# A change to a kernel

A Trainium2 kernel in raw Bass. Each change is traced through the code before it is run; then its result is given, and at the end why.

## The inputs

The reference program's inputs, by name, type and shape:

~~~text
x: float32 [12500, 48]
src: int32 [200000]
dst: int32 [200000]
edge_attr_16: float32 [200000, 16]
edge_weight: float32 [200000]
L1_gnn_W1: float32 [112, 128]
L1_gnn_b1: float32 [128]
L1_gnn_W2: float32 [128, 128]
L1_gnn_b2: float32 [128]
L1_gnn_W3: float32 [128, 48]
L1_gnn_b3: float32 [48]
L2_gnn_W: float32 [48, 48]
L2_gnn_b: float32 [48]
L3_gnn_W: float32 [48, 48]
L3_gnn_b: float32 [48]
L3_gnn_gamma: float32 [48]
L3_gnn_beta: float32 [48]
~~~

## The kernel

This version passes the check below. Parts that the changes do not touch are left out, as marked.

~~~python
from contextlib import ExitStack
import concourse.bass as bass
from concourse import mybir
P = 128
TILES = 8
SLOTS = 4
GROUP = P * TILES
WIN = 2 * P
F32 = mybir.dt.float32
BF16 = mybir.dt.bfloat16
FP8 = mybir.dt.float8e4
I32 = mybir.dt.int32
ALU = mybir.AluOpType
ACT = mybir.ActivationFunctionType
AX = mybir.AxisListType.X
HOPS = 10
START = 4
HC2 = 64
ALPHA = 0.1
EPS = 1e-5
CAP = 32
QB4 = P // CAP
NSRC = (18, 16, 16, 16, 16, 16)
NTILE = (18, 16, 16, 16, 16, 17)
OVR = 1
def build(nc, x, src, dst, edge_attr, edge_weight, W1, b1, W2, b2, W3, b3, L2_W, L2_b,
          L3_W, L3_b, gamma, beta, out):
    N, D = x.shape
    E = src.shape[0]
    DE = edge_attr.shape[1]
    H = W2.shape[0]
    KS = D + DE
    NB = -(-N // P)
    NFULL = N // P
    NREST = N - NFULL * P
    GFULL = E // GROUP
    EREST = E - GFULL * GROUP
    TP = EREST // TILES
    NG = -(-E // GROUP)
    NG += -NG % SLOTS
    WINDOWS = -(-NB // 2)
    HALF = TILES // 2
    HC = H + 1
    assert EREST % TILES == 0 and sum(NSRC) == NB and NB % 7 == 0
    NGRP = -(-NB // QB4)
    NSB = NB + 1
    SLOTW = NGRP * NSB
    NBATCH = len(NSRC)
    FIRST_TILE = [sum(NTILE[:b]) for b in range(NBATCH)]
    G_COLS = [n * P // 4 for n in NSRC]
    BATCH_COLS = [g + n * P // 2 for g, n in zip(G_COLS, NTILE)]
    BATCH_AT = [sum(BATCH_COLS[:b]) for b in range(NBATCH)]
    ROW_COLS = sum(BATCH_COLS)
    KEYS = 2 * NB
    ctx = ExitStack()
    with ctx:
# ... lines 57 to 73 left out
        dst_f = sb("dst_f", [P, NG + SLOTS, TILES])
# ... lines 75 to 78 left out
        far = sb("far", [P, 1])
        base = sb("base", [P, NG + 1])
# ... lines 81 to 95 left out
        A_TMP = (NB + 1) * HC
# ... lines 97 to 102 left out
        def part(at, n, dt=F32):
# ... lines 104 to 114 left out
        dloc = sb("dloc", [P, SLOTS, TILES])
# ... lines 116 to 121 left out
        iota_b = sb("iota_b", [P, WIN], BF16)
        row_i = sb("row_i", [P, 1], I32)
        row = sb("row", [P, 1])
        ident = sb("ident", [P, P])
        ones = sb("ones", [P, P])
        banks = pb("banks", [P, 8, 512])
        ps = [banks[:, 2 * i:2 * i + 2, :] for i in range(3)]
        psT, ps1, ps2 = ps[1][:, 0, :], ps[1][:, 1, :], ps[2][:, 0, :]
# ... lines 130 to 191 left out
                def link(ins):
                    n[0] += 1
                    ins.then_inc(i_step, 1)
                    dve.wait_ge(i_step, n[0])
# ... lines 196 to 263 left out
        W1_s = sb("W1_s", [P, H])
# ... lines 265 to 268 left out
        W2_s = sb("W2_s", [H, H])
        W3_s = sb("W3_s", [H, D])
# ... lines 271 to 273 left out
        b1_c = sb("b1_c", [H, 1])
        b2_c = sb("b2_c", [H, 1])
# ... lines 276 to 332 left out
                def link(ins):
                    n[0] += 1
                    ins.then_inc(k_step, 1)
                    dve.wait_ge(k_step, n[0])
# ... lines 337 to 349 left out
        with nc.Block() as block:
            ranks = [banks[:, 2 * u:2 * u + 2, :] for u in range(2)]
            totals = [banks[:, 4 + u, 0:KEYS] for u in range(2)]
# ... lines 353 to 390 left out
            def _(dve):
# ... lines 392 to 399 left out
                def turn(t, last):
                    for j in range(4):
                        g, u, h = t * 2 + j // 2, j % 2, j // 2
                        n = t * 4 + j
                        dve.wait_ge(read_out, n + 2)
                        if j < 2 or not last:
                            make_hot(t * 2 + (j + 2) // 2, (j + 2) % 4)
                        dve.wait_ge(ranked, n + (START + 1))
                        for k in range(HALF):
                            m = nc.vector.tensor_tensor_reduce(out=picked_rank[:, k, :], in0=ranks[u][:, k // 2, k % 2 * KEYS:(k % 2 + 1) * KEYS],
                                                               in1=by_key[:, j, k, :], scale=1.0, scalar=0.0, op0=ALU.mult, op1=ALU.add,
                                                               accum_out=rank_now[:, h, u * HALF + k:u * HALF + k + 1])
                        m.then_inc(read_out, 1)
                        if u:
                            dve.wait_ge(read_out, n + 3)
                            nc.vector.tensor_copy(rk[:, bass.ds(g, 1), :].rearrange("p a k -> p (a k)"), rank_now[:, h, :]).then_inc(rank_kept, 1)
# ... lines 416 to 434 left out
                def link(ins):
                    n[0] += 1
                    ins.then_inc(k_step, 1)
                    dve.wait_ge(k_step, n[0])
# ... lines 439 to 501 left out
        def aggregate_block(weighted):
            TG = SLOTS
            turns = NG // TG
            idx_ready, hot_ready, gathered, summed = (slot_sems(f"agg_{n}") for n in ("idx", "onehot", "gathered", "summed"))
            step, window, taken, added, scaled, high, rest, middle, parts_ready = (
                sem(f"agg_{n}") for n in ("step", "window", "slot_taken", "added", "scaled", "high", "rest", "middle", "parts"))
            nstep = 2 if weighted else 1
            with nc.Block() as block:
                def at(t, j):
                    return t * TG + j, j % SLOTS, t * (TG // SLOTS) + j // SLOTS
# ... lines 512 to 548 left out
                def _(dve):
# ... lines 550 to 555 left out
                    def make_onehots(t, j):
                        l, u, n = at(t, j)
                        g = l
                        dve.wait_ge(summed[u], n + 1)
                        nc.vector.tensor_scalar(dloc[:, u, :], dst_f[:, bass.ds(g, 1), :].rearrange("p a k -> p (a k)"),
                                                base[:, bass.ds(g, 1)], None, ALU.subtract).then_inc(step, 1)
                        if weighted:
                            nc.vector.tensor_copy(wl[:, u, :], wgt[:, bass.ds(g, 1), :].rearrange("p a k -> p (a k)")).then_inc(step, 1)
                        dve.wait_ge(step, (l + 1) * nstep)
                        onehots(onehot_b[:, u, :, :], dloc[:, u, :]).then_inc(hot_ready[u], 1)
                    def add_sums(t, j):
                        l, u, n = at(t, j)
                        blk = dve.value_load(base_blk[0:1, bass.ds(l, 1)], min_val=0, max_val=NB - 1)
                        here = acc[:, bass.ds(blk * D, 2 * D)].rearrange("p (a f) -> p a f", a=2)
# ... lines 570 to 611 left out
        def count_sources():
            keys = onehot_b[:, 0, :, 0:2 * P].rearrange("p k (a e) -> p k a e", a=2)
            held, local = stage()
            shown, counted, step = (local(f"count_{n}") for n in ("shown", "counted", "step"))
# ... lines 616 to 667 left out
        def place_slots():
# ... lines 669 to 677 left out
            tile_hot, row_hot, valued, summed, placed = (local(f"place_{n}") for n in ("tile_hot", "row_hot", "valued", "summed", "placed"))
            with nc.Block() as block:
# ... lines 680 to 696 left out
                def _(dve):
                    def make_rows(g, u):
                        dve.wait_ge(valued, g + 1)
                        dve.wait_ge(valued_a, g + 1)
                        nc.vector.tensor_tensor(by_row[u], rows_rep, row_keys[:, bass.ds(g, 1), :].broadcast_to([P, 2 * CAP, TILES]), ALU.is_equal).then_inc(row_hot, 1)
                    def make_values(g, u):
                        shape = [P, HALF, 2, 2 * CAP]
                        dve.wait_ge(row_hot, g + 1)
                        dve.wait_ge(summed, g + 1)
# ... lines 706 to 708 left out
                    def make_tiles(g, u):
                        shape = [P, TILES, NSB]
                        dve.wait_ge(summed, g + 1)
                        nc.vector.tensor_tensor(by_tile[u], iota[:, 0:NSB].unsqueeze(1).broadcast_to(shape),
                                                src_tile[:, bass.ds(g, 1), :].rearrange("p a k -> p (a k)").unsqueeze(2).broadcast_to(shape),
                                                ALU.is_equal).then_inc(tile_hot, 1)
                    def add_slots(g, u):
                        blk = dve.value_load(base_blk[0:1, bass.ds(g, 1)], min_val=0, max_val=NB - 1)
                        here = slots[:, bass.ds(blk * NSB, NSB)]
                        dve.wait_ge(summed, g + 3)
                        dve.wait_ge(placed, g + 3)
                        nc.vector.tensor_tensor(here, here, banks[:, u, 0:NSB], ALU.add).then_inc(placed, 1)
# ... lines 721 to 725 left out
                    nc.vector.tensor_copy(rows_rep, iota_b[:, 0:2 * CAP].unsqueeze(2).broadcast_to([P, 2 * CAP, TILES])).then_inc(prepared, 1)
                    nc.vector.tensor_copy(row_keys, slot_row).then_inc(prepared, 1)
                    dve.wait_ge(prepared, 2)
                    def turn(g, u, more):
                        if more:
                            make_rows(g + 2, u)
                        add_slots(g, u)
                        if more:
                            make_values(g + 2, u)
                            make_tiles(g + 2, u)
# ... lines 736 to 745 left out
                def _(pe):
                    pe.sem_inc(summed, 2)
                    with pe.Fori(0, NG // 2) as t:
                        for u in range(2):
# ... lines 750 to 757 left out
                            m.then_inc(summed, 1)
# ... lines 759 to 765 left out
            with nc.Block() as block:
                def move(eng, v):
                    n = 0
                    for q in range(QB4):
                        rows = slice(q * CAP, (q + 1) * CAP)
# ... lines 771 to 792 left out
                    def link(ins):
                        n[0] += 1
                        ins.then_inc(d_step, 1)
                        dve.wait_ge(d_step, n[0])
# ... lines 797 to 828 left out
            ACT_B = NBATCH - 1
            ACT_TILES = slice(FIRST_TILE[ACT_B], FIRST_TILE[ACT_B] + NTILE[ACT_B])
            neg_key = part(28700, NTILE[ACT_B])
            far = part(23800, NTILE[ACT_B] * P // 2, BF16)
# ... lines 833 to 843 left out
            with nc.Block() as block:
                @block.vector
                def _(dve):
                    nc.vector.memset(degrees, 0.0).then_inc(deg_zero, 1)
                    with dve.Fori(0, NGRP) as d:
                        for b in range(NBATCH):
                            at = bass.ds(d * NSB + FIRST_TILE[b], NTILE[b])
# ... lines 851 to 853 left out
                            by_tile_inner(src_tiles(b), lo_b[:, at]).then_inc(src_hot, 1)
                            if b != ACT_B:
                                dve.wait_ge(sent[b], d * 16 + 16)
                                by_tile_outer(s_part(b), dst_b[:, at]).then_inc(s_hot, 1)
# ... lines 858 to 860 left out
                def _(pe):
# ... lines 862 to 864 left out
                    with pe.Fori(0, NGRP) as d:
                        for b in range(NBATCH):
                            pe.wait_ge(src_hot, d * NBATCH + (b + 1))
                            pe.wait_ge(g_kept, d * NBATCH + (b + 1))
                            for i in range(NSRC[b]):
                                s = FIRST_TILE[b] + i
                                nc.tensor.matmul(degrees[:, s:s + 1], src_tiles(b)[:, :, i], ones_b[:, 0:1], start=False, stop=True,
                                                 skip_group_check=True)
# ... lines 873 to 878 left out
                def _(act):
                    act.sem_inc(s_hot_a, 1)
                    with act.Fori(0, NGRP) as d:
# ... lines 882 to 900 left out
                        nc.scalar.activation(s_part(ACT_B), far, ACT.Relu, bias=1.0, scale=-1.0).then_inc(s_hot_a, 1)
# ... lines 902 to 935 left out
        def spmm(x_raw, frm, again):
# ... lines 937 to 946 left out
            with nc.Block() as block:
# ... lines 948 to 970 left out
                def _(act):
                    if again:
                        for c in range(XCH):
                            nc.scalar.copy(x_raw[:, chunk(c)], accD_raw[:, chunk(c)]).then_inc(x_taken, 1)
                    def copy_sums(d):
# ... lines 976 to 978 left out
                        nc.scalar.copy(group_sums[:, :].rearrange("p (q f) -> p q f", q=QB4), banks[:, 4:8, 0:3 * D]).then_inc(evac, 1)
                    def turn(d, first):
                        for b in range(NBATCH):
                            n = d * NBATCH + b
                            act.wait_ge(s_done, n + 1)
                            act.sem_inc(top_seen, 1)
                            for h in range(H_SPLIT):
                                tiles, bank = bank_tiles(b, h)
                                if NTILE[b] > NSRC[b] and h == H_SPLIT - 1:
                                    act.wait_ge(ov_done, d + (1 + OVR))
                                    act.sem_inc(top_seen, 1)
                                act.wait_ge(m_done, n * H_SPLIT + (h + 1))
                                m = nc.scalar.copy(as_bank(mp_b[:, b % 3, 0, tiles, :, 1]), bank)
                                if H_SPLIT == 1 and NTILE[b] > NSRC[b]:
                                    m = nc.scalar.copy(mp_b[:, b % 3, 0, NSRC[b], :, 1], banks[:, 2 * (b % 2) + 1, NSRC[b] // 2 * D:(NSRC[b] // 2 + 1) * D])
                                m.then_inc(top_done, 1)
                                if b == 1 and h == COPY_AFTER and not first:
                                    copy_sums(d)
# ... lines 997 to 1001 left out
                def _(pool):
                    def add_up(d, c):
                        here = accD_raw[:, bass.ds((d - 1) * (QB4 * D), QB4 * D)].rearrange("p (q f) -> p q f", q=QB4)
# ... lines 1005 to 1009 left out
                        nc.gpsimd.tensor_tensor(here, here if c else start, sums[:, :, c, :], ALU.add).then_inc(added_up, 1)
                    pool.sem_inc(added_up, 3)
                    pool.sem_inc(ov_done, OVR)
                    def turn(t, first):
                        for i in range(OVR):
                            for b in range(NBATCH):
                                n = t * (OVR * NBATCH) + (i * NBATCH + b)
                                pool.wait_ge(r_done, n * H_SPLIT + 3 * H_SPLIT)
                                nc.gpsimd.tensor_tensor(mp[:, b % 3, 2, 0:NTILE[b], :], mp[:, b % 3, 1, 0:NTILE[b], :],
                                                        mp_b[:, b % 3, 1, 0:NTILE[b], :, 1], ALU.subtract).then_inc(lo_done, 1)
                                if b == (2 if first else 0):
                                    if again and first:
                                        pool.wait_ge(x_stored, 16)
                                    pool.wait_ge(ov_done, t * OVR + (i + 1))
                                    nc.gpsimd.tensor_copy(idx_now[:, i:i + 1], idx_ov[:, bass.ds(t * OVR + i, 1)]).then_inc(ov_picked, 1)
                                    pool.wait_ge(ov_picked, t * OVR + (i + 1))
                                    pool.sem_inc(ov_seen, 1)
                                    pool.indirect_dma_start(
                                        out=ov_rows[:, i, :], out_offset=None, in_=table,
                                        in_offset=bass.IndirectOffsetOnAxis(ap=idx_now[:, i:i + 1], axis=0),
                                    ).then_inc(ov_in[i], 16)
                                if b >= 3 and not first:
                                    add_up(t * OVR + i, b - 3)
# ... lines 1033 to 1036 left out
                def _(dve):
                    def split_x(c):
                        if again:
                            dve.wait_ge(x_taken, c + 1)
                        nc.vector.tensor_tensor(x_rest[:, chunk(c)], x_raw[:, chunk(c)], x_split[:, chunk(c), 1], ALU.subtract).then_inc(x_resting, 1)
                        dve.wait_ge(x_resting, c + 1)
                        nc.vector.tensor_tensor(x_low[:, chunk(c)], x_rest[:, chunk(c)], rest_split[:, chunk(c), 1], ALU.subtract).then_inc(x_ready, 1)
# ... lines 1044 to 1046 left out
                    def turn(t, first):
                        for i in range(OVR):
                            d = t * OVR + i
                            for b in range(NBATCH):
# ... lines 1051 to 1053 left out
                                at = d * NSB + FIRST_TILE[b]
# ... lines 1055 to 1081 left out
                    here, start = (v[:, last].rearrange("p (q f) -> p q f", q=QB4) for v in (accD_raw, frm))
                    for c in range(3):
                        nc.vector.tensor_tensor(here, here if c else start, banks[:, 4:8, c * D:(c + 1) * D], ALU.add).then_inc(last_added, 1)
                        dve.wait_ge(last_added, c + 1)
                @block.tensor
                def _(pe):
                    def gather(d, b):
# ... lines 1089 to 1091 left out
                        hot = ring[b][:, 0:G_COLS[b]].bitcast(FP8)
# ... lines 1093 to 1102 left out
                    def scatter(d, b):
# ... lines 1104 to 1107 left out
                        hot = ring[b][:, G_COLS[b]:BATCH_COLS[b]].bitcast(BF16)
                        for i in range(NTILE[b]):
                            for q in range(QB4):
                                rows = slice(q * CAP, (q + 1) * CAP)
# ... lines 1112 to 1166 left out
        def layernorm(x, y, to):
            step, sq, rt = sem("ln_step"), sem("ln_squared"), sem("ln_root")
            with nc.Block() as block:
                @block.vector
                def _(dve):
                    n = [0]
                    def link(ins):
                        n[0] += 1
                        ins.then_inc(step, 1)
                        dve.wait_ge(step, n[0])
                    wide = [P, NB, D]
                    link(nc.vector.tensor_tensor(to, x, y, ALU.add))
                    link(nc.vector.tensor_reduce(s1[:, :], to, AX, ALU.add))
                    link(nc.vector.tensor_scalar(s1[:, :], s1[:, :], 1.0 / D, None, ALU.mult))
                    link(nc.vector.tensor_tensor(to, to, s1[:, :].unsqueeze(2).broadcast_to(wide), ALU.subtract))
                    dve.wait_ge(sq, 1)
                    link(nc.vector.tensor_reduce(s2[:, :], tmp[:, :, :], AX, ALU.add))
# ... lines 1184 to 1186 left out
                    link(nc.vector.tensor_tensor(to, to, s2[:, :].unsqueeze(2).broadcast_to(wide), ALU.mult))
                @block.scalar
                def _(act):
                    act.wait_ge(step, 4)
                    nc.scalar.activation(tmp[:, :, :], to, ACT.Square).then_inc(sq, 1)
                    act.wait_ge(step, 6)
                    nc.scalar.activation(s1[:, :], s2[:, :], ACT.Sqrt).then_inc(rt, 1)
            clear([step, sq, rt])
# ... lines 1195 to 1198 left out
                @block.sync
                def _(sp):
                    sp.dma_start(table_v, frm).then_inc(s, 16)
                    sp.wait_ge(s, 16)
                @block.scalar
                def _(act):
                    act.dma_start(in_order.rearrange("(b p) f -> p b f", p=P), xc_raw[:, 0:(NB + 1) * D].rearrange("p (b f) -> p b f", f=D)).then_inc(r, 16)
                    act.wait_ge(r, 16)
            clear([s, r])
        def store_table(frm):
            s = sem("table_stored_again")
            with nc.Block() as block:
                @block.sync
                def _(sp):
                    sp.dma_start(table_v, frm).then_inc(s, 16)
                    sp.wait_ge(s, 16)
            clear([s])
        store_both(xc[:, :, :])
# ... lines 1217 to 1259 stand in the diff
        def live(q):
            return not isinstance(q, int) or 0 <= q < 2 * NG
        def half_steps(eng, step, looped, last):
# ... lines 1263 to 1272 stand in the diff
        with nc.Block() as block:
            @block.vector
            def _(dve):
                nc.vector.memset(sweep0[:, :], 0.0)
                nc.vector.memset(f01_raw[:, AT:HT], 0.0)
        with nc.Fori(0, sweeps1):
            with nc.Block() as block:
                @block.sync
                def _(sp):
                    def load_dst(g, u, p, free):
                        when(sp, hotT_ready, free)
                        sp.dma_start(dst_rows[:, u, 0:p * TILES],
                                     dst[bass.ds(g * GROUP, p * TILES)].rearrange("(a e) -> a e", a=1).broadcast_to([P, p * TILES])).then_inc(dst_in[u], 16)
                    def load_xwin(g, u, free):
                        at = sp.value_load(first_at[0:1, bass.ds(g, 1)], min_val=0, max_val=NB * P - 1)
                        when(sp, transposed, free)
                        sp.dma_start(xwin[:, u, :], in_order[bass.ds(at, P), :]).then_inc(xwin_in[u], 16)
                    def load_attr(g, u, p, free):
# ... lines 1291 to 1298 left out
                    with sp.Fori(0, NT - 2) as t:
                        for u in range(SLOTS):
                            g = t * SLOTS + (SLOTS + u)
                            load_dst(g, u, P, t * QT + (2 * u + 2))
                            load_xwin(g, u, t * QT + (2 * u + 2 + FREE))
                            load_attr(g, u, P, t * SLOTS + (SLOTS + u + 1))
                    for u in range(SLOTS):
                        g = (NT - 1) * SLOTS + u
                        at, p = (g, P) if g < GFULL else (g, TP) if g == GFULL and TP else (0, P if GFULL else TP)
                        load_dst(at, u, p, 2 * g - 6)
                        load_xwin(g, u, 2 * g - 6 + FREE)
                        load_attr(at, u, p, g + 1)
                @block.gpsimd
                def _(pool):
                    with pool.Fori(0, NT) as t:
                        for u in range(SLOTS):
                            pool.wait_ge(idx_ready[u], t + 1)
                            pool.wait_ge(transposed, t * QT + (2 * u + 2))
                            pool.sem_inc(taken, 1)
                            for k in range(TILES):
                                pool.indirect_dma_start(
                                    out=rows[:, u, k, 0:D], out_offset=None, in_=table,
                                    in_offset=bass.IndirectOffsetOnAxis(ap=idx[:, u, k:k + 1], axis=0),
                                ).then_inc(gathered[u], 16)
                @block.scalar
                def _(act):
                    def set_indices(g, u):
                        nc.scalar.copy(idx[:, u, :], src_i[:, bass.ds(g, 1), :].rearrange("p a k -> p (a k)")).then_inc(idx_ready[u], 1)
# ... lines 1327 to 1356 stand in the diff
                    def link(ins):
# ... lines 1358 to 1364 stand in the diff
                    link(nc.vector.tensor_scalar(first_w, first0[:, :], sweep0[:, 0:1], None, ALU.add))
                    link(nc.vector.tensor_copy(first_at[0:1, :], first_w[0:1, :]))
                    link(nc.vector.tensor_scalar(row_w, first_w, row[:, 0:1], None, ALU.add))
# ... lines 1368 to 1376 stand in the diff
                        when(dve, dst_in[u], t * 16 + 16)
                        when(dve, transposed, q + (FREE - 1))
# ... lines 1379 to 1441 stand in the diff
                                pe.wait_ge(gathered[u], t * (16 * TILES) + 16 * TILES)
# ... lines 1443 to 1467 stand in the diff
        def node_linear(width, frm, weight, to):
            stage = work[:, 0:CH * width].rearrange("p (c f) -> p c f", c=CH)
            stageT = [work[0:width, 1024 + v * CH * P:1024 + (v + 1) * CH * P] for v in range(2)]
            carried, carried_pe = sem("linear_carried"), sem("linear_carried_pe")
            staged, turned, kept, mapped, placed = (sem(f"linear_{n}") for n in ("staged", "turned", "kept", "mapped", "placed"))
            F = min(CH, 4)
            def turns(eng, turn):
                if TURNS > 2:
                    with eng.Fori(0, TURNS // 2 - 1) as h:
                        turn(h * 2, 0, True)
                        turn(h * 2 + 1, 1, True)
                turn(TURNS - 2, 0, True)
                turn(TURNS - 1, 1, False)
            with nc.Block() as block:
                @block.vector
                def _(dve):
                    def turn(c, v, more):
                        if more:
                            dve.wait_ge(turned, c + 1)
                            dve.sem_inc(carried, 1)
                            nc.vector.tensor_copy(stage, frm((c + 1) * CH, CH)).then_inc(staged, 1)
                        dve.wait_ge(mapped, c + 3)
                        dve.sem_inc(carried, 1)
                        nc.vector.tensor_copy(to(c * CH, CH), ps[0][:, v, 0:CH * D].rearrange("p (c f) -> p c f", c=CH)).then_inc(placed, 1)
                    nc.vector.tensor_copy(stage, frm(0, CH)).then_inc(staged, 1)
                    turns(dve, turn)
                @block.tensor
                def _(pe):
                    def transposes(v):
                        pe.sem_inc(carried_pe, 1)
                        for b in range(CH):
                            m = nc.tensor.transpose(ps[1 + v][0:width, b // 4, b % 4 * P:(b % 4 + 1) * P], stage[:, b, :], ident[:, :])
                        m.then_inc(turned, 1)
                    def turn(c, v, more):
                        if more:
                            pe.wait_ge(staged, c + 2)
                            pe.wait_ge(kept, c + 1)
                            transposes(1 - v)
                        pe.wait_ge(kept, c + 2)
                        pe.wait_ge(placed, c + 1)
                        for b in range(CH):
                            m = nc.tensor.matmul(ps[0][:, v, b * D:(b + 1) * D], stageT[v][:, b * P:(b + 1) * P], weight[:, :], start=True, stop=True)
                        m.then_inc(mapped, 1)
                    pe.sem_inc(placed, 2)
                    pe.sem_inc(kept, 1)
                    pe.sem_inc(mapped, 2)
                    pe.wait_ge(staged, 1)
                    transposes(0)
                    turns(pe, turn)
                @block.scalar
                def _(act):
                    def turn(c, v, more):
                        act.wait_ge(turned, c + 1)
                        act.wait_ge(mapped, c + 1)
                        m = nc.scalar.copy(stageT[v][:, 0:F * P], ps[1 + v][0:width, 0, 0:F * P])
                        if CH > F:
                            m = nc.scalar.copy(stageT[v][:, F * P:CH * P], ps[1 + v][0:width, 1, 0:(CH - F) * P])
                        m.then_inc(kept, 1)
                    turns(act, turn)
            clear([staged, turned, kept, mapped, placed, carried, carried_pe])
        wide = [P, NB, D]
        def steps(body):
            step, asked, rooted = sem("steps_step"), sem("steps_asked"), sem("steps_rooted")
            roots = []
            with nc.Block() as block:
                @block.vector
                def _(dve):
                    n = [0]
                    def link(ins):
                        n[0] += 1
                        ins.then_inc(step, 1)
                        dve.wait_ge(step, n[0])
# ... lines 1540 to 1546 left out
                def _(act):
                    for i, (at, v) in enumerate(roots):
                        act.wait_ge(asked, i + 1)
                        act.wait_ge(step, at)
# ... lines 1551 to 1657 left out
~~~

## The check

Each version is built for the chip and then run in the instruction-level simulator with its race detector on. The run must end, and the outputs must be finite and agree with the reference within bounds. A version can fail by a data race, a semaphore race, a deadlock, NaN or inf, wrong values, a read of memory that it has not written, or a refusal by the build. The simulator fills memory that was never written with NaN and refuses most reads of bytes that still belong to an earlier tile.

## Change 1, to the kernel above

~~~diff
--- before.py
+++ after.py
@@ -1217,43 +1217,53 @@
         HQ = HALF * P
         HD = D + 1
         P3 = 3 * HD
+        NPARTS = 4
         assert KS == HC2
         AT = SLOTS * TILES * KS
         HT = AT + SLOTS * TILES * DE
         rows = f01_raw[:, 0:AT].rearrange("p (u k f) -> p u k f", u=SLOTS, k=TILES)
         attr = f01_raw[:, AT:HT].rearrange("p (u k f) -> p u k f", u=SLOTS, k=TILES)
         assert HT <= NGRP * QB4 * D
-        l1_at = [A_TMP]
+        l1_at = [(NB + 1) * HD + 13]
         def l1_part(n, dt=F32):
             l1_at[0] += n
             assert l1_at[0] <= A_END
             return part(l1_at[0] - n, n, dt)
-        hot = l1_part(SLOTS * TILES * WIN // 2, BF16).rearrange("p (u k n) -> p u k n", u=SLOTS, k=TILES)
+        hot = l1_part(SLOTS * TILES * P // 2, BF16).rearrange("p (u k n) -> p u k n", u=SLOTS, k=TILES)
         hotT = l1_part(2 * HQ).rearrange("p (q e) -> p q e", q=2)
         rowsT = l1_part(2 * HQ).rearrange("p (q e) -> p q e", q=2)
         h1T = l1_part(2 * HQ).rearrange("p (q e) -> p q e", q=2)
-        h2T = l1_part(2 * HQ).rearrange("p (q e) -> p q e", q=2)
-        parts = l1_part(HALF * P3, BF16).rearrange("p (q k f) -> p q k f", q=2, k=HALF)
-        rest = l1_part(2 * HALF * D).rearrange("p (q k f) -> p q k f", q=2, k=HALF)
-        gsum = l1_part(2 * HD).rearrange("p (a f) -> p a f", a=2)
+        h2T = l1_part(4 * HQ).rearrange("p (q e) -> p q e", q=4)
+        parts = l1_part(NPARTS * TILES * P3 // 2, BF16).rearrange("p (q k f) -> p q k f", q=NPARTS, k=TILES)
+        rest = l1_part(2 * TILES * D).rearrange("p (q k f) -> p q k f", q=2, k=TILES)
+        gsum = l1_part(HD)
+        gsplit = l1_part(2 * HD).rearrange("p (a f) -> p a f", a=2)
+        side = l1_part(2 * (NG + 1)).rearrange("p (g a) -> p g a", a=2)
         dst_rows = l1_part(SLOTS * GROUP).bitcast(I32).rearrange("p (u e) -> p u e", u=SLOTS)
         xwin = l1_part(SLOTS * D).rearrange("p (u f) -> p u f", u=SLOTS)
         keys = l1_part(NG * TILES).rearrange("p (g k) -> p g k", k=TILES)
         beyond = l1_part(NG * TILES).rearrange("p (g k) -> p g k", k=TILES)
+        off_w = l1_part(NG * TILES).rearrange("p (g k) -> p g k", k=TILES)
+        dst_mod = beyond.bitcast(I32)
         first_w = l1_part(NG + 1)
         row_w = l1_part(NG + 1)
         first_at = l1_part(NG + 1).bitcast(I32)
-        psM = banks[:, 5, 0:HALF * D].rearrange("p (k f) -> p k f", k=HALF)
-        totals = [banks[:, 0:2, 0:P3], banks[:, 6:8, 0:P3]]
+        psT2 = [banks[:, v, :] for v in range(2)]
+        ps12 = [banks[:, 2 + v, :] for v in range(2)]
+        ps22 = [banks[:, 4 + v, :] for v in range(2)]
+        psM = banks[:, 6, 0:TILES * D].rearrange("p (k f) -> p k f", k=TILES)
+        totals = banks[:, 7, 0:P3]
+        L_LIN1, L_LIN2, L_MAP, L_HOT, L_SUM, L_DONE = 2, 4, 7, 8, 10, 11
         gathered, attr_in, dst_in, xwin_in, idx_ready = (slot_sems(f"l1_{n}") for n in ("gathered", "attr", "dst", "xwin", "idx"))
         (window, taken, dloc_ready, attr_placed, hotT_ready, hot_ready, transposed, rowsT_ready, lin1, h1T_ready, lin2, h2T_ready,
-         mapped, hi_ready, rest_ready, mid_ready, lo_ready, summed_q, added, folded) = (
+         mapped, hi_ready, rest_ready, mid_ready, lo_ready, summed, added, split_up, folded) = (
             sem(f"l1_{n}") for n in ("window", "taken", "dloc", "attr_placed", "hotT", "onehot", "transposed", "rowsT", "lin1", "h1T", "lin2",
-                                     "h2T", "mapped", "hi", "rest", "mid", "lo", "summed", "added", "folded"))
+                                     "h2T", "mapped", "hi", "rest", "mid", "lo", "summed", "added", "split", "folded"))
         NT = NG // SLOTS
         QT = 2 * SLOTS
         FREE = 2 * SLOTS
-        assert NT > 2
+        HEAD = 2
+        assert NT > HEAD + 2
         def when(eng, s, n):
             if not isinstance(n, int) or n > 0:
                 eng.wait_ge(s, n)
@@ -1263,10 +1273,11 @@
             def turn(q0, g0, t0):
                 for i in range(QT):
                     step(i, lambda lag: (q0(i - lag), g0((i - lag) // 2), t0((i - lag) // QT)))
-            turn(lambda n: n, lambda n: n, lambda n: n)
+            for tt in range(HEAD):
+                turn(lambda n: tt * QT + n, lambda n: tt * SLOTS + n, lambda n: tt + n)
             with eng.Fori(0, looped) as t:
-                turn(lambda n: t * QT + (QT + n), lambda n: t * SLOTS + (SLOTS + n), lambda n: t + (1 + n))
-            for tt in range(looped + 1, NT):
+                turn(lambda n: t * QT + (HEAD * QT + n), lambda n: t * SLOTS + (HEAD * SLOTS + n), lambda n: t + (HEAD + n))
+            for tt in range(looped + HEAD, NT):
                 turn(lambda n: tt * QT + n, lambda n: tt * SLOTS + n, lambda n: tt + n)
             for i in range(last):
                 step(i, lambda lag: (2 * NG + i - lag, NG + (i - lag) // 2, NT + (i - lag) // QT))
@@ -1327,30 +1338,30 @@
                     for u in range(SLOTS):
                         set_indices(u, u)
                     def step(i, at):
-                        q3, q2, q1, (q, g, t) = at(3)[0], at(2)[0], at(1)[0], at(0)
-                        now, other = i % 2, (i + 1) % 2
-                        if live(q3):
-                            when(act, mapped, q3 + 1)
-                            when(act, summed_q, q3 - 1)
-                            nc.scalar.copy(parts[:, other, :, 0:D], psM).then_inc(hi_ready, 1)
+                        q3, g3, q2, g2, q1, (q, g, t) = at(L_MAP)[0], at(L_MAP)[1], at(L_LIN2)[0], at(L_LIN2)[1], at(L_LIN1)[0], at(0)
+                        now, w, r = i % 2, (i - L_MAP) // 2 % NPARTS, (i - L_MAP) // 2 % 2
+                        if live(q3) and now:
+                            when(act, mapped, g3 + 1)
+                            when(act, summed, g3 - (NPARTS - 1))
+                            nc.scalar.copy(parts[:, w, :, 0:D], psM).then_inc(hi_ready, 1)
                         if live(q2):
                             when(act, lin2, q2 + 1)
-                            when(act, mapped, q2 - 1)
-                            nc.scalar.activation(h2T[:, now, :], ps2, ACT.Relu, bias=b2_c[:, 0:1]).then_inc(h2T_ready, 1)
-                        if live(q3):
-                            when(act, rest_ready, q3 + 1)
-                            nc.scalar.copy(parts[:, other, :, HD:HD + D], rest[:, other, :, :]).then_inc(mid_ready, 1)
+                            when(act, mapped, g2 - 1)
+                            nc.scalar.activation(h2T[:, i % 4, :], ps22[now], ACT.Relu, bias=b2_c[:, 0:1]).then_inc(h2T_ready, 1)
+                        if live(q3) and now:
+                            when(act, rest_ready, g3 + 1)
+                            nc.scalar.copy(parts[:, w, :, HD:HD + D], rest[:, r, :, :]).then_inc(mid_ready, 1)
                         if live(q1):
                             when(act, lin1, q1 + 1)
                             when(act, lin2, q1 - 1)
-                            nc.scalar.activation(h1T[:, other, :], ps1, ACT.Relu, bias=b1_c[:, 0:1]).then_inc(h1T_ready, 1)
+                            nc.scalar.activation(h1T[:, now, :], ps12[now], ACT.Relu, bias=b1_c[:, 0:1]).then_inc(h1T_ready, 1)
                         if live(q):
                             when(act, transposed, q + (FREE + 1))
                             when(act, lin1, q - 1)
-                            nc.scalar.copy(rowsT[:, now, :], psT).then_inc(rowsT_ready, 1)
+                            nc.scalar.copy(rowsT[:, now, :], psT2[now]).then_inc(rowsT_ready, 1)
                             if now:
                                 set_indices(g + SLOTS, i // 2)
-                    half_steps(act, step, NT - 1, 3)
+                    half_steps(act, step, NT - HEAD, L_MAP - 1)
                 @block.vector
                 def _(dve):
                     n = [0]
@@ -1358,7 +1369,7 @@
                         n[0] += 1
                         ins.then_inc(window, 1)
                         dve.wait_ge(window, n[0])
-                    link(nc.vector.memset(psT, 0.0))
+                    link(nc.vector.memset(banks[:, 0:2, :], 0.0))
                     link(nc.vector.memset(parts[:, :, :, D:HD], 1.0))
                     link(nc.vector.memset(parts[:, :, :, HD + D:2 * HD], 0.0))
                     link(nc.vector.memset(parts[:, :, :, 2 * HD + D:P3], 0.0))
@@ -1368,9 +1379,16 @@
                     link(nc.vector.tensor_scalar(base[:, :], base0[:, :], sweep0[:, 0:1], None, ALU.add))
                     link(nc.vector.tensor_scalar(base_blk[:, :], base[0:1, :], 1.0 / P, None, ALU.mult))
                     link(nc.vector.tensor_scalar(sweep0[:, :], sweep0[:, :], float(P), None, ALU.add))
-                    link(nc.vector.tensor_tensor(keys, dst_f[:, 0:NG, :], base[:, 0:NG].unsqueeze(2).broadcast_to([P, NG, TILES]), ALU.subtract))
-                    link(nc.vector.tensor_scalar(beyond, keys, float(P) - 0.5, None, ALU.is_gt))
-                    link(nc.vector.tensor_scalar(beyond, beyond, far[:, 0:1], None, ALU.mult))
+                    link(nc.vector.tensor_tensor(side[:, :, 1], first_w, base[:, :], ALU.subtract))
+                    link(nc.vector.tensor_scalar(side[:, :, 1], side[:, :, 1], row[:, 0:1], None, ALU.is_gt))
+                    link(nc.vector.tensor_scalar(side[:, :, 0], side[:, :, 1], -1.0, 1.0, ALU.mult, ALU.add))
+                    link(nc.vector.tensor_copy(dst_mod, dst_f[:, 0:NG, :]))
+                    link(nc.vector.tensor_scalar(dst_mod, dst_mod, P - 1, None, ALU.bitwise_and))
+                    link(nc.vector.tensor_copy(keys, dst_mod))
+                    link(nc.vector.tensor_tensor(off_w, dst_f[:, 0:NG, :], first_w[:, 0:NG].unsqueeze(2).broadcast_to([P, NG, TILES]), ALU.subtract))
+                    link(nc.vector.tensor_scalar(beyond, off_w, float(P) - 0.5, 1024.0, ALU.is_gt, ALU.mult))
+                    link(nc.vector.tensor_tensor(keys, keys, beyond, ALU.add))
+                    link(nc.vector.tensor_scalar(beyond, off_w, -0.5, 1024.0, ALU.is_lt, ALU.mult))
                     link(nc.vector.tensor_tensor(keys, keys, beyond, ALU.add))
                     dve.sem_inc(attr_placed, SLOTS)
                     def turn_dst(q, g, t, u, j):
@@ -1379,63 +1397,71 @@
                         mine = dst_rows[:, u, :].rearrange("p (e k) -> p k e", k=TILES)[:, HALF * j:HALF * j + HALF, :]
                         nc.vector.tensor_scalar(hotT[:, j, :].rearrange("p (k e) -> p k e", k=HALF), mine,
                                                 row_w[:, bass.ds(g, 1)], None, ALU.is_equal).then_inc(hotT_ready, 1)
-                    def make_onehots(q, g, t, u):
+                    def place_attr(q, g, t, u):
                         when(dve, attr_in[u], t * 16 + 16)
                         when(dve, transposed, q + 2)
                         nc.vector.tensor_copy(rows[:, u, :, D:KS], attr[:, u, :, :]).then_inc(attr_placed, 1)
-                        when(dve, summed_q, q - 6)
+                    def make_onehots(q, g, t, u):
+                        when(dve, summed, g - (SLOTS - 1))
                         nc.vector.tensor_copy(dloc[:, u, :], keys[:, bass.ds(g, 1), :].rearrange("p a k -> p (a k)")).then_inc(dloc_ready, 1)
                         when(dve, dloc_ready, g + 1)
                         for k in range(TILES):
-                            m = nc.vector.tensor_scalar(hot[:, u, k, :], iota_b[:, :], dloc[:, u, k:k + 1], None, ALU.is_equal)
+                            m = nc.vector.tensor_scalar(hot[:, u, k, :], iota_b[:, 0:P], dloc[:, u, k:k + 1], None, ALU.is_equal)
                         m.then_inc(hot_ready, 1)
                     def step(i, at):
-                        q3, next_half, next_group, done = at(3)[0], at(-1), at(-2), at(7)
-                        now, other = i % 2, (i + 1) % 2
-                        if live(q3):
-                            when(dve, hi_ready, q3 + 1)
-                            when(dve, lo_ready, q3 - 1)
-                            nc.vector.tensor_tensor(rest[:, other, :, :], psM, parts[:, other, :, 0:D], ALU.subtract).then_inc(rest_ready, 1)
+                        (q3, g3, _), next_half, next_group, hot_group, done = at(L_MAP), at(-1), at(-2), at(L_HOT), at(L_DONE)
+                        now, other, w, r = i % 2, (i + 1) % 2, (i - L_MAP) // 2 % NPARTS, (i - L_MAP) // 2 % 2
+                        if live(q3) and now:
+                            when(dve, hi_ready, g3 + 1)
+                            when(dve, lo_ready, g3 - 1)
+                            nc.vector.tensor_tensor(rest[:, r, :, :], psM, parts[:, w, :, 0:D], ALU.subtract).then_inc(rest_ready, 1)
                         if live(next_half[0]):
                             turn_dst(*next_half, (i + 1) // 2 % SLOTS, other)
                         if live(next_group[0]) and not now:
-                            make_onehots(*next_group, (i // 2 + 1) % SLOTS)
-                        if live(q3):
-                            when(dve, mid_ready, q3 + 1)
-                            nc.vector.tensor_tensor(parts[:, other, :, 2 * HD:2 * HD + D], rest[:, other, :, :], parts[:, other, :, HD:HD + D],
+                            place_attr(*next_group, (i // 2 + 1) % SLOTS)
+                        if live(hot_group[0]) and not now:
+                            make_onehots(*hot_group, (i - L_HOT) // 2 % SLOTS)
+                        if live(q3) and now:
+                            when(dve, mid_ready, g3 + 1)
+                            nc.vector.tensor_tensor(parts[:, w, :, 2 * HD:2 * HD + D], rest[:, r, :, :], parts[:, w, :, HD:HD + D],
                                                     ALU.subtract).then_inc(lo_ready, 1)
                         if live(done[0]) and now:
                             q, g, t = done
-                            when(dve, summed_q, q + 2)
+                            when(dve, summed, g + 1)
                             when(dve, folded, g)
-                            nc.vector.tensor_reduce(gsum, totals[(i - 7) // 2 % 2].rearrange("p a (c f) -> p a f c", c=3), AX, ALU.add).then_inc(added, 1)
+                            nc.vector.tensor_reduce(gsum, totals.rearrange("p (c f) -> p f c", c=3), AX, ALU.add).then_inc(added, 1)
                             blk = dve.value_load(base_blk[0:1, bass.ds(g, 1)], min_val=0, max_val=NB - 1)
                             here = acc[:, bass.ds(blk * HD, 2 * HD)].rearrange("p (a f) -> p a f", a=2)
                             when(dve, added, g + 1)
-                            nc.vector.tensor_tensor(here, here, gsum, ALU.add).then_inc(folded, 1)
-                    make_onehots(0, 0, 0, 0)
+                            nc.vector.tensor_tensor(gsplit, gsum.unsqueeze(1).broadcast_to([P, 2, HD]),
+                                                    side[:, bass.ds(g, 1), :].rearrange("p a c -> p (a c)").unsqueeze(2).broadcast_to([P, 2, HD]),
+                                                    ALU.mult).then_inc(split_up, 1)
+                            when(dve, split_up, g + 1)
+                            nc.vector.tensor_tensor(here, here, gsplit, ALU.add).then_inc(folded, 1)
+                    place_attr(0, 0, 0, 0)
                     turn_dst(0, 0, 0, 0, 0)
-                    half_steps(dve, step, NT - 2, 6)
+                    half_steps(dve, step, NT - HEAD - 1, L_DONE - 1)
                 @block.tensor
                 def _(pe):
                     pe.sem_inc(transposed, FREE)
                     def step(i, at):
-                        q4, g4, q3, q2, q1, (q, g, t) = at(4)[0], at(4)[1], at(3)[0], at(2)[0], at(1)[0], at(0)
-                        now, other = i % 2, (i + 1) % 2
-                        if live(q3):
-                            when(pe, h2T_ready, q3 + 1)
-                            when(pe, rest_ready, q3)
-                            for k in range(HALF):
-                                m = nc.tensor.matmul(psM[:, k, :], h2T[:, other, k * P:(k + 1) * P], W3_s[:, :], start=True, stop=True)
+                        (q4, g4, _), (q3, g3, _), q2, q1, (q, g, t) = at(L_SUM), at(L_MAP), at(L_LIN2)[0], at(L_LIN1)[0], at(0)
+                        now = i % 2
+                        if live(q3) and now:
+                            when(pe, h2T_ready, q3 + 2)
+                            when(pe, rest_ready, g3)
+                            for k in range(TILES):
+                                m = nc.tensor.matmul(psM[:, k, :], h2T[:, (i - L_MAP + k // HALF) % 4, k % HALF * P:(k % HALF + 1) * P], W3_s[:, :],
+                                                     start=True, stop=True)
                             m.then_inc(mapped, 1)
                         if live(q2):
                             when(pe, h1T_ready, q2 + 1)
-                            when(pe, h2T_ready, q2)
-                            nc.tensor.matmul(ps2, W2_s[:, :], h1T[:, now, :], start=True, stop=True).then_inc(lin2, 1)
+                            when(pe, h2T_ready, q2 - 1)
+                            nc.tensor.matmul(ps22[now], W2_s[:, :], h1T[:, now, :], start=True, stop=True).then_inc(lin2, 1)
                         if live(q1):
                             when(pe, rowsT_ready, q1 + 1)
-                            when(pe, h1T_ready, q1)
-                            nc.tensor.matmul(ps1, W1_s[:, :], rowsT[:, other, :], start=True, stop=True).then_inc(lin1, 1)
+                            when(pe, h1T_ready, q1 - 1)
+                            nc.tensor.matmul(ps12[now], W1_s[:, :], rowsT[:, now, :], start=True, stop=True).then_inc(lin1, 1)
                         if live(q):
                             u = i // 2
                             if not now:
@@ -1443,25 +1469,22 @@
                                 pe.wait_ge(xwin_in[u], t * 16 + 16)
                                 pe.wait_ge(attr_placed, g + (SLOTS + 1))
                             pe.wait_ge(hotT_ready, q + 1)
-                            when(pe, rowsT_ready, q)
-                            nc.tensor.matmul(psT[HC2:HC2 + D, :], xwin[:, u, :], hotT[:, now, :], start=True, stop=True, skip_group_check=True)
+                            when(pe, rowsT_ready, q - 1)
+                            nc.tensor.matmul(psT2[now][HC2:HC2 + D, :], xwin[:, u, :], hotT[:, now, :], start=True, stop=True, skip_group_check=True)
                             for k in range(HALF):
-                                m = nc.tensor.transpose(psT[0:KS, k * P:(k + 1) * P], rows[:, u, HALF * now + k, :], ident[:, :])
+                                m = nc.tensor.transpose(psT2[now][0:KS, k * P:(k + 1) * P], rows[:, u, HALF * now + k, :], ident[:, :])
                             m.then_inc(transposed, 1)
-                        if live(q4):
-                            u, v = (i - 4) // 2 % SLOTS, (i - 4) // 2 % 2
-                            if not now:
-                                when(pe, added, g4 - 1)
-                                when(pe, hot_ready, g4 + 1)
-                            when(pe, lo_ready, q4 + 1)
-                            for k in range(HALF):
-                                for h in range(2):
-                                    m = nc.tensor.matmul(totals[v][:, h, :], hot[:, u, HALF * now + k, h * P:(h + 1) * P], parts[:, now, k, :],
-                                                         start=HALF * now + k == 0, stop=HALF * now + k == TILES - 1)
-                            m.then_inc(summed_q, 1)
-                    half_steps(pe, step, NT - 1, 4)
+                        if live(q4) and not now:
+                            when(pe, added, g4)
+                            when(pe, hot_ready, g4 + 1)
+                            when(pe, lo_ready, g4 + 1)
+                            for k in range(TILES):
+                                m = nc.tensor.matmul(totals, hot[:, (i - L_SUM) // 2 % SLOTS, k, :], parts[:, (i - L_SUM) // 2 % NPARTS, k, :],
+                                                     start=k == 0, stop=k == TILES - 1)
+                            m.then_inc(summed, 1)
+                    half_steps(pe, step, NT - HEAD, L_SUM - 1)
             clear([*attr_in, *dst_in, *xwin_in, *idx_ready, window, taken, dloc_ready, attr_placed, hotT_ready, hot_ready, transposed, rowsT_ready,
-                   lin1, h1T_ready, lin2, h2T_ready, mapped, hi_ready, rest_ready, mid_ready, lo_ready, summed_q, added, folded], gathered)
+                   lin1, h1T_ready, lin2, h2T_ready, mapped, hi_ready, rest_ready, mid_ready, lo_ready, summed, added, split_up, folded], gathered)
         CH = 7
         TURNS = NB // CH
         assert NB % CH == 0 and TURNS % 2 == 0
~~~

### Trace

1. Hunks in order.
- Allocation: `l1_at` starts at `(NB + 1) * HD + 13`. `hot` halves to width P, `h2T` gets 4 slots, `parts` 4 slots of 8 tiles, `rest` 2 of 8 tiles. New: `gsplit`, `side`, `off_w`, `dst_mod` (an alias of `beyond`). Banks: `psT2` 0-1, `ps12` 2-3, `ps22` 4-5, `psM` 6, `totals` 7. `summed` replaces `summed_q`; `split_up` is new.
- `half_steps`: two unrolled head turns.
- ACT step: lags 2, 4, 7; map work on odd i only.
- DVE preamble: memset of banks 0-1, `side`, keys as dst mod 128.
- DVE step: `place_attr` split from `make_onehots` (lag 8); fold at lag 11 through `gsplit`.
- PE step: new lags, one sum per group at lag 10; `clear` gains `summed`, `split_up`.

2. Space and banks. `KS == HC2` gives D + DE = 64, so P3 < 195 and `totals` fits bank 7. `psM` needs 8·D ≤ 512, which holds. `A_END` and the extent of `acc` stand in lines left out, so no total can be formed. The fold touches `acc` up to (NB-1)·HD + 2·HD = (NB+1)·HD, below the new start. `part` is left out, so the alignment effect of the 13 is unseen.

3. Index arithmetic. At global step s = turn·8 + i, `at(lag)` gives q = s - lag. With lag 7 and odd i, q3 is even, the first half of group g3 = q3/2. Tail steps run s = 2NG … 2NG+last-1.
- ACT, last 6: ends at 2NG+5, q3 = 2NG-2, the last group; q2 = 2NG-1 falls at 2NG+3.
- PE, last 9: ends at 2NG+8, q4 = 2NG-2.
- DVE, last 10: ends at 2NG+9, done = 2NG-2.
All groups are covered. Tail i = 8, 9 give `now` and slots modulo 2 and 4, consistent since NG is a multiple of 4. In the loop s ≥ 16, so q ≥ 5 and g ≥ 2 for lag 11. The lowest symbolic waits: `summed` g3-3 at s=17 is 5-3 = 2, `summed` g-3 at s=16 is 1, `added` g4 = 3. None is negative, which is what HEAD = 2 secures. DVE unrolls its last turn, so `live` sees integers for lags -1, -2.

4. `h2T` slots. ACT writes q2 = s-4 into slot `i % 4` = q2 mod 4. PE reads `(i - L_MAP + k // HALF) % 4` = q3, q3+1 mod 4 after `h2T_ready >= q3 + 2`. At s=7: slots 0, 1, wait 2; ACT writes q2=1 at s=5. Overwrite: q2=4 has g2=2 and waits `mapped >= 1`, group 0's reads done. PE maps group 0 at s=7, ACT needs it at s=8. Closed.

5. Double banks. lin2 of q2 into `ps22[q2 % 2]` waits `h2T_ready >= q2 - 1`, so q2-2 has been read out. lin1 likewise with `h1T_ready`, and `psT2[now]` with `rowsT_ready >= q - 1`. ACT's `h1T` write waits `lin2 >= q1 - 1`: q1-2 = s-4, issued by PE in the same step s, needing only ACT's step s-2. `rowsT` waits `lin1 >= q - 1`, also PE's step s. PE at step s never needs those ACT writes of step s, so no cycle forms. The memset of `banks[:, 0:2, :]` is linked before `hotT_ready` first rises and covers partitions of both banks that PE leaves unwritten.

6. `psM`, bank 6. PE writes group g3 after `rest_ready >= g3`; DVE's read for g3-1 itself waited `hi_ready`, so ACT's read is done too and the two readers never overlap. `rest[r]` waits `lo_ready >= g3 - 1`; that op waited `mid_ready`, which covers ACT's read of the slot. `parts[w]`: ACT waits `summed >= g3 - 3`, group g3-4 summed; mid and lo writes follow through `hi_ready`, `rest_ready`. PE's slot `(i - 10) // 2 % 4` equals g4 mod 4, matching w.

7. `hot` and `dloc`. Group g is built at s = 2g+8 after `summed >= g - 3`; PE sums g-4 at s = 2g+2. PE needs `hot_ready >= g + 1` at 2g+10 and `lo_ready >= g + 1` from DVE step 2g+7. The `dloc[u]` rewrite follows `summed`, which follows `hot_ready` of g-4. In order.

8. Bank 7, now single. PE sum g at 2g+10 waits `added >= g`; DVE's reduce for g-1 is at 2g+9 and waits `summed >= g` from PE step 2g+8. Is there a cycle inside DVE step 2g+9? Its earlier work needs the map of g+1 at PE step 2g+9, and `turn_dst` for q = s+1 waits `transposed >= q + 7`, i.e. transposes through q-2 = s-1. All precede PE's sum at 2g+10. PE's transposes at step s need `hotT_ready >= s + 1`, from DVE step s-1. No cycle. `start=k == 0` opens the only group in that bank.

9. `gsum`, `gsplit`, `here`. The reduce waits `folded >= g`, which implies the previous split read `gsum` and the previous add read `gsplit`. `added`, `split_up` order the three ops on DVE. The Trainium skill, "VectorE: DVE Perf Modes", states that same-engine read-after-write needs such a wait; both are present.

10. `place_attr` keeps both waits and its position. The `summed_q` wait left with `make_onehots` and guarded only `hot`/`dloc`. Within an even DVE step, `place_attr(g+1)` waits `transposed >= q + 2`, far behind PE.

11. Preamble writes. `side[:, :, 1]` is written over NG+1 entries from `first_w` and `base`, both written just above; `side[:, :, 0]` = 1 - that. `dst_mod` is consumed into `keys` before `beyond` is rewritten, each op linked. Across sweeps the block boundary separates them. `bitwise_and` runs int32 to int32 with the immediate 127; the Trainium skill, "DVE: scalar operands, raw-bit mode, write accounting and state across instructions", states that in bit-vector mode an immediate is a raw 32-bit pattern, so the mask is exact if 127 is carried as an integer, which is the builder's matter. Padding values of `dst_f` are set in lines left out; a huge one would be cast to int32, but `off_w` masks it by 1024 anyway.

12. Values. An edge counts when 0 ≤ dst - first_w ≤ 127, the same window `hotT` selects through `row_w`. Its key is dst mod 128. With base the block start of first_w and δ = first_w - base, rows r ≥ δ lie in block `blk`, rows r < δ in `blk+1`. `side[1]` = (δ > row) gives exactly that. Example δ=40, dst = base+130: key 2, side[1] = 1, lands in blk+1 row 2. Both `first_w` and `base` advance by `sweep0`, so δ is constant and windows tile without overlap. That `base0` is the 128-floor of `first0` rests on lines left out; `base_blk = base / P` agrees with it. Masked keys 1024…1151 never match `iota_b[:, 0:P]`. A masked edge is excluded outright.

13. Weighing. No wait was found short, no cycle, and tail counts reach the last group on all three engines. The riskiest new access is the single `totals` bank, closed by `when(pe, added, g4)` and `when(dve, summed, g + 1)`. Residual doubts lie in unseen lines: the space assert, alignment after the 13, and the relation of `base0` to `first0`. The forecast is a pass.

Verdict before the run: it passes the check (chance of passing: 77 in 100).

### Result

The version passed the check. It also gave the right result on a Trainium2 chip.

## Why change 1 passed

A near version failed with a data race:

~~~text
PsumBankConflict: PSUM bank conflict (core 0): Activation READ(banks) and the earlier PE WRITE(banks) both use PSUM bank 6, partitions 0-31, and nothing orders them: the earlier instruction is PE instruction #186501 and engine Activation is only synchronized with PE instructions through #186490.
Prior Instruction I-7239 :  PE Matmult out=[dt.float32@banks_set+3408:[[4096, 128], [1, 48]]] in=[dt.float32@W3_s_set:[[48, 128], [1, 48]], dt.float32@arena_set+10880:[[30144, 128], [1, 128]]] start_tensor_calc=True stop_tensor_calc=True tile_size=(128, 128) tile_position=(0, 0)  update:S[l1_mapped]++1
[cut]
~~~

From that version to this one (the hunks that bear on the fault; 5 others are left out):

~~~diff
--- before.py
+++ after.py
@@ -1252,10 +1252,10 @@
         ps12 = [banks[:, 2 + v, :] for v in range(2)]
         ps22 = [banks[:, 4 + v, :] for v in range(2)]
-        psM2 = [banks[:, 6, v * HALF * D:(v + 1) * HALF * D].rearrange("p (k f) -> p k f", k=HALF) for v in range(2)]
-        totals = [banks[:, 7, v * 256:v * 256 + P3] for v in range(2)]
-        L_LIN1, L_LIN2, L_MAP, L_SUM, L_DONE = 2, 4, 6, 8, 11
+        psM = banks[:, 6, 0:TILES * D].rearrange("p (k f) -> p k f", k=TILES)
+        totals = banks[:, 7, 0:P3]
+        L_LIN1, L_LIN2, L_MAP, L_HOT, L_SUM, L_DONE = 2, 4, 7, 8, 10, 11
         gathered, attr_in, dst_in, xwin_in, idx_ready = (slot_sems(f"l1_{n}") for n in ("gathered", "attr", "dst", "xwin", "idx"))
         (window, taken, dloc_ready, attr_placed, hotT_ready, hot_ready, transposed, rowsT_ready, lin1, h1T_ready, lin2, h2T_ready,
-         mapped, hi_ready, rest_ready, mid_ready, lo_ready, summed_q, added, split_up, folded) = (
+         mapped, hi_ready, rest_ready, mid_ready, lo_ready, summed, added, split_up, folded) = (
             sem(f"l1_{n}") for n in ("window", "taken", "dloc", "attr_placed", "hotT", "onehot", "transposed", "rowsT", "lin1", "h1T", "lin2",
                                      "h2T", "mapped", "hi", "rest", "mid", "lo", "summed", "added", "split", "folded"))
@@ -1339,17 +1339,17 @@
                         set_indices(u, u)
                     def step(i, at):
-                        q3, q2, q1, (q, g, t) = at(L_MAP)[0], at(L_LIN2)[0], at(L_LIN1)[0], at(0)
-                        now, w = i % 2, (i - L_MAP) % NPARTS
-                        if live(q3):
-                            when(act, mapped, q3 + 1)
-                            when(act, summed_q, q3 - (NPARTS - 1))
-                            nc.scalar.copy(parts[:, w, :, 0:D], psM2[now]).then_inc(hi_ready, 1)
+                        q3, g3, q2, g2, q1, (q, g, t) = at(L_MAP)[0], at(L_MAP)[1], at(L_LIN2)[0], at(L_LIN2)[1], at(L_LIN1)[0], at(0)
+                        now, w, r = i % 2, (i - L_MAP) // 2 % NPARTS, (i - L_MAP) // 2 % 2
+                        if live(q3) and now:
+                            when(act, mapped, g3 + 1)
+                            when(act, summed, g3 - (NPARTS - 1))
+                            nc.scalar.copy(parts[:, w, :, 0:D], psM).then_inc(hi_ready, 1)
                         if live(q2):
                             when(act, lin2, q2 + 1)
-                            when(act, mapped, q2 - 1)
-                            nc.scalar.activation(h2T[:, now, :], ps22[now], ACT.Relu, bias=b2_c[:, 0:1]).then_inc(h2T_ready, 1)
-                        if live(q3):
-                            when(act, rest_ready, q3 + 1)
-                            nc.scalar.copy(parts[:, w, :, HD:HD + D], rest[:, now, :, :]).then_inc(mid_ready, 1)
+                            when(act, mapped, g2 - 1)
+                            nc.scalar.activation(h2T[:, i % 4, :], ps22[now], ACT.Relu, bias=b2_c[:, 0:1]).then_inc(h2T_ready, 1)
+                        if live(q3) and now:
+                            when(act, rest_ready, g3 + 1)
+                            nc.scalar.copy(parts[:, w, :, HD:HD + D], rest[:, r, :, :]).then_inc(mid_ready, 1)
                         if live(q1):
                             when(act, lin1, q1 + 1)
@@ -1410,10 +1410,10 @@
                         m.then_inc(hot_ready, 1)
                     def step(i, at):
-                        q3, next_half, next_group, hot_group, done = at(L_MAP)[0], at(-1), at(-2), at(L_SUM - 2), at(L_DONE)
-                        now, other, w = i % 2, (i + 1) % 2, (i - L_MAP) % NPARTS
-                        if live(q3):
-                            when(dve, hi_ready, q3 + 1)
-                            when(dve, lo_ready, q3 - 1)
-                            nc.vector.tensor_tensor(rest[:, now, :, :], psM2[now], parts[:, w, :, 0:D], ALU.subtract).then_inc(rest_ready, 1)
+                        (q3, g3, _), next_half, next_group, hot_group, done = at(L_MAP), at(-1), at(-2), at(L_HOT), at(L_DONE)
+                        now, other, w, r = i % 2, (i + 1) % 2, (i - L_MAP) // 2 % NPARTS, (i - L_MAP) // 2 % 2
+                        if live(q3) and now:
+                            when(dve, hi_ready, g3 + 1)
+                            when(dve, lo_ready, g3 - 1)
+                            nc.vector.tensor_tensor(rest[:, r, :, :], psM, parts[:, w, :, 0:D], ALU.subtract).then_inc(rest_ready, 1)
                         if live(next_half[0]):
                             turn_dst(*next_half, (i + 1) // 2 % SLOTS, other)
@@ -1446,11 +1446,12 @@
                     pe.sem_inc(transposed, FREE)
                     def step(i, at):
-                        q4, g4, q3, q2, q1, (q, g, t) = at(L_SUM)[0], at(L_SUM)[1], at(L_MAP)[0], at(L_LIN2)[0], at(L_LIN1)[0], at(0)
+                        (q4, g4, _), (q3, g3, _), q2, q1, (q, g, t) = at(L_SUM), at(L_MAP), at(L_LIN2)[0], at(L_LIN1)[0], at(0)
                         now = i % 2
-                        if live(q3):
-                            when(pe, h2T_ready, q3 + 1)
-                            when(pe, rest_ready, q3 - 1)
-                            for k in range(HALF):
-                                m = nc.tensor.matmul(psM2[now][:, k, :], h2T[:, now, k * P:(k + 1) * P], W3_s[:, :], start=True, stop=True)
+                        if live(q3) and now:
+                            when(pe, h2T_ready, q3 + 2)
+                            when(pe, rest_ready, g3)
+                            for k in range(TILES):
+                                m = nc.tensor.matmul(psM[:, k, :], h2T[:, (i - L_MAP + k // HALF) % 4, k % HALF * P:(k % HALF + 1) * P], W3_s[:, :],
+                                                     start=True, stop=True)
                             m.then_inc(mapped, 1)
                         if live(q2):
~~~

The rule comes from the Trainium skill, "PSUM — Partial Sum Buffer": two engines may not touch one bank and quadrant at once, even at disjoint columns, so the guard is per bank.

The near version split bank 6 into `psM2[0]` and `psM2[1]` and let PE run ahead with `when(pe, rest_ready, q3 - 1)`. That frees the half being rewritten, not the bank. In the message, I-7239 writes 48 columns at offset 3408 = 6·512 + 336, and 336 = 4·48 + 3·48. This is the last `W3_s` matmul of `psM2[1]`, the one that raises `l1_mapped`. The ScalarE reader is cut from the message; the only ScalarE read of bank 6 in the printed step is the copy out of `psM2[now]`, and `mapped` and `rest_ready` order that copy against writes to its own half, so the reader is the copy out of `psM2[0]`. The skill page records such a collision on trn2 as an error with wrong reads; the near version on a chip is not run.

This version makes bank 6 one buffer, `psM`, filled once per group. `when(pe, rest_ready, g3)` holds PE until VectorE has read group g3-1. That read waited on `hi_ready`, so ScalarE's copy has finished too, and `when(act, mapped, g3 + 1)` orders the next read. The original kernel had the same protection: one `psM` in bank 5 behind `when(pe, rest_ready, q3)`.

The trace in hindsight. The forecast was right. Step 6 decided it: the chain `hi_ready`, `rest_ready`, `mapped` gives bank 6 one user at a time. Step 13 ranked `totals` as the riskiest access, while the near version failed first on bank 6; step 8 closed bank 7 by the same kind of wait. 

Step 2 (`A_END`, `acc`, `part`), step 11 (padding of `dst_f`, the integer immediate) and step 12 (`base0` against `first0`) rested on left-out lines or on the builder. The pass and the chip result settle those for this input.

To carry over. When a change deepens a pipeline by double-buffering PSUM in raw Bass, compute the bank of each buffer. Two halves of one bank on the same partitions are one buffer for ordering, so TensorE's write must wait for every reader of the bank's previous use.
